# A change to a kernel

A Trainium2 kernel in raw Bass. Each change is traced through the code before it is run; then its result is given, and at the end why.

## The inputs

From the reference program:

~~~python
kernel_name = 'mk_gnn_preln_d4_gnn_r8_d1b5dc'
~~~

The reference program's inputs, by name, type and shape:

~~~text
x: float32 [384, 1024]
src: int32 [6144]
dst: int32 [6144]
edge_type_5: int32 [6144]
edge_type_8: int32 [6144]
edge_weight: float32 [6144]
L0_gnn_edge_type_weights: float32 [4]
L0_gnn_wq: float32 [1024, 1024]
L0_gnn_bq: float32 [1024]
L0_gnn_wk: float32 [1024, 1024]
L0_gnn_bk: float32 [1024]
L0_gnn_wv: float32 [1024, 1024]
L0_gnn_bv: float32 [1024]
L0_gnn_wiq: float32 [1024, 1024]
L0_gnn_biq: float32 [1024]
L0_gnn_wik: float32 [1024, 1024]
L0_gnn_bik: float32 [1024]
L0_gnn_wiv: float32 [1024, 1024]
L0_gnn_biv: float32 [1024]
L0_gnn_wo: float32 [1024, 1024]
L0_gnn_bo: float32 [1024]
L1_gnn_weight: float32 [8, 1024, 1024]
L1_gnn_root: float32 [1024, 1024]
L1_gnn_bias: float32 [1024]
L1_gnn_w_gate: float32 [2048, 1024]
L1_gnn_b_gate: float32 [1024]
L2_gnn_W_self0: float32 [1024, 1024]
L2_gnn_W_neigh0: float32 [1024, 1024]
L2_gnn_b0: float32 [1024]
L2_gnn_W_self1: float32 [1024, 1024]
L2_gnn_W_neigh1: float32 [1024, 1024]
L2_gnn_b1: float32 [1024]
L3_gnn_bias: float32 [1024]
~~~

## The kernel

This version passes the check below. Parts that the changes do not touch are left out, as marked.

~~~python
from contextlib import ExitStack
import concourse.bass as bass
from concourse import mybir
ALU = mybir.AluOpType
ACT = mybir.ActivationFunctionType
AX = mybir.AxisListType
F32 = mybir.dt.float32
F32R = mybir.dt.float32r
I32 = mybir.dt.int32
P = 128
RING = 4
EPS = 1e-5
# ... lines 13 to 23 left out
def build(nc, x, src, dst, et5, et8, ew, etw, wq, bq, wk, bk, wv, bv, wiq, biq, wik, bik, wiv, biv,
# ... lines 25 to 31 left out
    NT = N // P
# ... lines 33 to 42 left out
    with ctx:
        def sb(name, shape, dt, scope=ctx):
            return scope.enter_context(nc.sbuf_tensor(name, shape, dt))
        def sem(name):
            return ctx.enter_context(nc.semaphore(name))
        xres = sb("xres", [P, NT, D], F32)
        ident = sb("ident", [P, P], F32)
        ones_r = sb("ones_r", [P, P], F32R)
        total_r = sb("total_r", [P, NT, N], F32R)
        mask = sb("mask", [P, NT, N], F32)
        with ExitStack() as scope:
            sc_more = sb("sc_more", [P, 2, NT, N], F32, scope)
        rel_r = sb("rel_r", [P, 2, NT, N], F32R)
        rows_b = sb("rows_b", [P, RING, CHUNKS * P], F32)
        e_col = sb("e_col", [P, 4, EC], F32)
        spare_i = sb("spare_i", [P, 2, EC], I32)
        etw_b = sb("etw_b", [P, 4], F32)
        sp = sb("sp", [P, 6, 4], F32)
        spare = sb("spare", [P, 2, EC], F32)
        order = sb("order", [P, (2 * GROUP - 1) * P], F32)
        same = sb("same", [P, 2, GROUP * P], F32)
        met = sb("met", [P, 2, EC], F32)
        moved = sb("moved", [P, 3, EC], F32)
        picked = sb("picked", [P, 3, CHUNKS], F32)
        edge_val = sb("edge_val", [P, EC], F32)
        type_val = sb("type_val", [P, EC], F32)
        weight_sum = sb("weight_sum", [P, EC], F32)
        cell = sb("cell", [P, 3, EC], I32)
        brow = sb("brow", [P, D], F32)
        bcol = sb("bcol", [P, 6 * KT], F32)
        b_in = sb("b_in", [6 * KT, P], F32)
        stats = sb("stats", [P, NT, 2, 6], F32)
        mv = sb("mv", [P, NT, 2], F32)
        std = sb("std", [P, NT, 1], F32)
        rstd = sb("rstd", [P, NT, 1], F32)
        shift = sb("shift", [P, NT, 1], F32)
        epsc = sb("epsc", [P, 1], F32)
        unread = sb("unread", [P, 2], F32)
        raw = [sb(f"raw{i}", [P, D], F32) for i in range(RING)]
        whi_all = sb("whi_all", [P, RING, KT, P], F32R)
        wlo_all = sb("wlo_all", [P, RING, KT, P], F32R)
        whi = [whi_all[:, i, :, :] for i in range(RING)]
        wlo = [wlo_all[:, i, :, :] for i in range(RING)]
        wt = [xres[:, i, :] for i in range(2)]
        wt_tiles = [w.rearrange("p (c f o) -> p f c o", c=4, f=KT) for w in wt]
        whi_row = [w[:, :, :].rearrange("p k n -> p (k n)") for w in whi]
        wlo_row = [w[:, :, :].rearrange("p k n -> p (k n)") for w in wlo]
        graph_base = nc.sbuf_base
        with ExitStack() as scope:
            sb("left_over", [P, (3 * 2 * KT * N - NT * D)], F32, scope)
            h0 = sb("h0", [P, NT, D], F32, scope)
            e_in = sb("e_in", [EC, 4, P], I32, scope)
            e_row = sb("e_row", [EC, 4, P], F32, scope)
        with ExitStack() as scope:
            acts = sb("acts", [P, 4, 2, KT, N], F32R, scope)
        with ExitStack() as scope:
            sb("places_0_2", [P, 3, 2, KT, N], F32R, scope)
            pt = [sb(f"pt_{s}", [P, 2, NT, N], F32R, scope) for s in ("hi", "lo")]
            rinv_cols = sb("rinv_cols", [P, 2, NT, P], F32, scope)
            sb("rest_of_place_3", [P, 2 * KT * N - 4 * NT * N - 2 * NT * P], F32, scope)
            v_st = sb("v_st", [P, 2, 2, NT, P], F32R, scope)
            nmax = sb("nmax", [P, 4, NT], F32, scope)
            rsum = sb("rsum", [P, 4, NT], F32, scope)
# ... lines 106 to 113 left out
            sb("place_0", [P, 2, KT, N], F32R, scope)
            wo_t = [sb(f"wo_t_{s}", [P, RING, KT, P], F32R, scope) for s in ("hi", "lo")]
        with ExitStack() as scope:
            u = sb("u", [P, NT, D], F32, scope)
            h_row = [sb(f"h_row_{s}", [P, NT, D], F32R, scope) for s in ("hi", "lo")]
            mean_f = sb("mean_f", [P, 2, N], F32, scope)
            mean = [sb(f"mean_{s}", [P, 2, N], F32R, scope) for s in ("hi", "lo")]
            planes = sb("planes", [P, N], F32R, scope)
            inv = sb("inv", [P, N], F32, scope)
            w3 = [sb(f"w3_{s}", [P, NT, N], F32R, scope) for s in ("hi", "lo")]
            h = sb("h", [P, NT, D], F32, scope)
            h_t = [sb(f"h_t_{s}", [P, KT, N], F32R, scope) for s in ("hi", "lo")]
        tanh_u = rows_b[:, :, :].rearrange("p r c -> p (r c)").rearrange("p (t d) -> p t d", t=NT)
        u_t = [a[:, :, :].rearrange("p t d -> p (t d)").rearrange("p (k n) -> p k n", k=KT)
               for a in h_row]
        rows_d = nc.dram_tensor("rows_d", (2, E), F32, kind="Internal").ap()
        mask_d = nc.dram_tensor("mask_d", (N * N + GROUP * P, 1), F32, kind="Internal").ap()
        count_d = nc.dram_tensor("count_d", (R * N * N + GROUP * P, 1), F32, kind="Internal").ap()
        weight_d = nc.dram_tensor("weight_d", (N * N + GROUP * P, 1), F32, kind="Internal").ap()
        def plane(table, r):
            return table[r * N * N:(r + 1) * N * N, 0].rearrange("(t p n) -> p t n", p=P, n=N)
        ps = ctx.enter_context(nc.psum_tensor("ps", [P, 8, 512], F32))
        names = """x_in ends_in edges_in etw_in bcol_in brow_in out_stored
            rows_stored mask_based tables_zeroed weights_zeroed mask_in weight_in
            ident_made order_made spare_made zeros_made ones_made mask_base_made
            key_made edge_rows edges_turned edge_cols edges_moved met_made rows_free
            sp_max sp_exp sp_ln sp_made type_val_made weight_sums total_made
            start_turned start_hi start_lo bcol_made
            half_stats_made var_ready std_ready shift_ready h_ready
            turned turn_hi turn_lo
            tile_turned weight_turned w_hi w_lo w_used out_hi out_lo
            v_cleared v_made v_hi v_lo
            scores_ready scores_read exp_ready sum_inverted
            probs_turned pt_hi pt_lo pv_done spread_made spread_read pair_made pair_hi pair_lo last_lo
            y_made y_added x_biased
            row_hi row_lo agg_ready agg_read mean_hi mean_lo
            u_ready u_tanh gate_sum gate_product x_gated
            mid_ready x_based x_done w3_hi w3_lo out_based out_psum out_done
            vec_chain pool_chain sum_ready half_ready planes_made inv_made held_vec held_pool""".split()
        S = {n: sem(n) for n in names}
        raw_in = [sem(f"raw_in{i}") for i in range(RING)]
        rows_in = [sem(f"rows_in{i}") for i in range(RING)]
        mask_scattered = [sem(f"mask_scattered{q}") for q in range(GROUP)]
        counts_added = [sem(f"counts_added{q}") for q in range(GROUP)]
        weights_added = [sem(f"weights_added{q}") for q in range(GROUP)]
        rel_in = [sem(f"rel_in{i}") for i in range(2)]
        x_part = [sem(f"x_part{nt}") for nt in range(NT)]
        x_half = sem("x_half")
        v_staged = [sem(f"v_staged_{s}") for s in ("even", "odd")]
        T_WO = 6 * KT
        V_UNITS = NT * KT // 2
        V_COLS = 2 * P
        V_BANK = (0, 1, 6, 7)
        ROWS = P // 2
        WO_BANK = (0, 2, 0, 2, 4, 6, 4, 6)
        T_ROOT = 7 * KT
        T_REL = T_ROOT + KT
# ... lines 171 to 215 left out
        def _(sp_):
# ... lines 217 to 336 left out
        def _(pe):
            def turn_edges():
                pe.wait_ge(S["edge_rows"], 1)
                for f in range(4):
                    mm = pe.transpose(ps[:, 2, P + EC * f:P + EC * f + EC], e_row[:, f, :], ident[0:EC, 0:EC])
                mm.then_inc(S["edges_turned"], 1)
            def turn_two(y, source, f):
                need(pe, S["turn_lo"], y)
                for i in range(2):
                    for nt in range(NT):
                        mm = pe.transpose(ps[:, 6 + i, P * nt:P * nt + P],
                                          source[:, nt, P * (f + i):P * (f + i) + P], ident[:, :])
                mm.then_inc(S["turned"], 2)
            def turn_tile(y, source, nt, blocks=FIRST):
                need(pe, S["turn_lo"], y - 1)
                for k in range(blocks):
                    mm = pe.transpose(ps[:, 6 + y % 2, P * k:P * k + P],
                                      source[:, nt, P * k:P * k + P], ident[:, :])
                mm.then_inc(S["turned"], 1)
            def turn_output(j):
# ... lines 357 to 364 left out
                    pe.wait_ge(S["pair_made"], H // 2)
                    pe.wait_ge(S["spread_read"], H // 2)
                if j > 5:
                    pe.wait_ge(S["w_lo"], T_WO + j - 1)
                for k in range(KT):
                    for f in range(2):
                        rows = slice(ROWS * f, ROWS * f + ROWS)
                        mm = pe.transpose(ps[:, WO_BANK[j] + f, ROWS * k:ROWS * k + ROWS],
                                          raw[j % RING][rows, P * k:P * k + P], ident[rows, rows])
                mm.then_inc(S["weight_turned"], 1)
            def column_tile(g, j, a, ready=None):
                pe.wait_ge(S["w_lo"], g * KT + (j + 1))
                i = 0
                for k in range(KT):
                    if ready:
                        ready(k)
                    for stationary, moving in ((whi, 0), (whi, 1), (wlo, 0)):
                        mm = pe.matmul(ps[:, j % 2, 0:N], stationary[j % RING][:, k, :],
                                       acts[:, a, moving, k, :], start=i == 0, stop=i == 3 * KT - 1)
                        i += 1
                mm.then_inc(S["w_used"], 1)
            pe.wait_ge(S["ident_made"], 2)
            for n, (nt, k0, k1) in enumerate(START):
                pe.wait_ge(S["h_ready"], n + 1)
                for k in range(k0, k1):
                    mm = pe.transpose(ps[:, 2 + 2 * nt + k // 4, P * (k % 4):P * (k % 4) + P],
                                      h0[:, nt, P * k:P * k + P], ident[:, :])
                mm.then_inc(S["start_turned"], 1)
            pe.wait_ge(S["start_lo"], 1)
            turn_edges()
            pe.wait_ge(S["bcol_in"], 16 * 6)
            pe.transpose(ps[:, 2, 0:6 * KT], b_in[:, :], ident[0:6 * KT, 0:6 * KT]).then_inc(S["bcol_made"], 1)
            def turned_at(k):
                n = 1 + min(n for n, (nt, k0, k1) in enumerate(START) if nt == NT - 1 and k < k1)
                if k == 0 or n > 1 + min(n for n, (nt, k0, k1) in enumerate(START) if nt == NT - 1 and k - 1 < k1):
                    pe.wait_ge(S["start_lo"], n)
            def eight_tiles(g, a, first=0, ready=None):
                for j in range(first, KT):
                    pe.wait_ge(S["out_lo"], g * KT + (j - 1 + O_CREDIT))
                    column_tile(g, j, a, ready if j == 0 else None)
            def value_unit(g, n):
                half, nt = divmod(n, NT)
                if nt == 0:
                    pe.wait_ge(S["w_lo"], g * KT + 2 * half + 2)
                if n < 2:
                    pe.wait_ge(S["out_lo"], g * KT + n - 1 + O_CREDIT)
                elif n >= len(V_BANK):
                    pe.wait_ge(S["v_lo"], n - len(V_BANK) + 1)
                slots = slice(2 * half % RING, 2 * half % RING + 2)
                for k in range(KT):
                    for a, weight in ((0, whi_all), (0, wlo_all), (1, whi_all)):
                        mm = pe.matmul(ps[:, V_BANK[n % 4], 0:V_COLS].rearrange("p (j o) -> p j o", j=2),
                                       acts[:, 3, a, k, P * nt:P * nt + P], weight[:, slots, k, :],
                                       start=k == 0 and a == 0 and weight is whi_all, stop=k == KT - 1 and a == 1)
                if nt < NT - 1:
                    mm.then_inc(S["v_made"], 1)
                else:
                    mm.then_inc(S["w_used"], 2)
            def scores(pair, nt):
# ... lines 424 to 441 left out
            def turn_probs(o, m):
# ... lines 443 to 447 left out
                for nt in range(NT):
                    mm = pe.transpose(ps[:, 4 + (o * NT + m) % 2, P * nt:P * nt + P],
                                      sc[o % 4][:, nt, P * m:P * m + P], ident[:, :])
# ... lines 451 to 466 left out
            def spread_sums(pair):
# ... lines 468 to 472 left out
                for nt in range(NT):
                    mm = pe.transpose(ps[:, 7, P * nt:P * nt + P], rinv_cols[:, pair % 2, nt, :], ident[:, :])
# ... lines 475 to 547 left out
            def first_tile(nt):
                pe.wait_ge(S["h_ready"], H_ALL[0] + nt + 1)
# ... lines 550 to 630 left out
            def own_product(t0, y0, source, q, edges, ready, ahead, bank_free=None):
# ... lines 632 to 634 left out
                def unit(nt):
                    pe.wait_ge(S["h_ready"], h0 + nt + 1)
                    turn_tile(y0 + nt, source, nt)
                for nt in range(NT):
# ... lines 639 to 641 left out
                    for k in range(FIRST):
# ... lines 643 to 648 left out
                        if nt == NT - 1 and k == 0:
                            pe.wait_ge(S["h_ready"], H_ALL[max(q - R + 1, 0) + 1])
# ... lines 651 to 703 left out
            def first_of(q, y0, at):
                def between(nt, n):
                    if (nt, n) in at:
                        if at[nt, n] == 0:
                            pe.wait_ge(S["agg_read"], (KT + 1) * (R + q - 1))
                        pe.wait_ge(S["h_ready"], H_ALL[q] + at[nt, n] + 1)
# ... lines 710 to 716 left out
            own_product(T_S0, Y_H2, h, R, total_r, lambda: None, 1)
            last_relation(R, T_N0, total_r, first_of(2, Y_MID, {(NT - 1, 0): 0, (NT - 1, 1): 1}))
            own_product(T_S1, Y_MID, h, R + 1, total_r, lambda: None, 2)
            def first_turned(nt, n):
                pe.wait_ge(S["agg_read"], (KT + 1) * (R + 2))
                pe.wait_ge(S["h_ready"], H_ALL[3] + 1)
                turn_tile(Y_H3, h, 0, NT)
            last_relation(R + 1, T_N1, total_r, first_turned, True)
            pe.wait_ge(S["h_ready"], H_ALL[3] + 2)
            turn_tile(Y_H3 + 1, h, 1, NT)
            pe.wait_ge(S["w3_lo"], 1)
            for nt in range(NT):
                for a, w in ((0, 0), (0, 1), (1, 0)):
                    if w == 0:
                        pe.wait_ge(S["turn_lo" if a else "turn_hi"], Y_H3 + nt + 1)
                    for k in range(NT):
                        mm = pe.matmul(ps[:, nt, 0:N], h_t[a][:, k, P * nt:P * nt + P], w3[w][:, k, :],
                                       start=k == 0 and a == w, stop=k == NT - 1 and a == 1)
                mm.then_inc(S["out_psum"], 1)
                if nt == 1:
                    pe.wait_ge(S["h_ready"], H_ALL[3] + 3)
                    turn_tile(Y_H3 + 2, h, 2, NT)
        @block.scalar
        def _(act):
            for f, field in enumerate((src, dst, et8, et5)):
                act.dma_start(e_in[:, f, :], field.rearrange("(c p) -> c p", p=P))\
                   .then_inc(S["ends_in" if f < 2 else "edges_in"], 16)
            act.wait_ge(S["ones_made"], 1)
            act.activation(std[:, 0, :], epsc[:, :], ACT.Sqrt).then_inc(S["ones_made"], 1)
            act.dma_start(etw_b[:, :], etw.partition_broadcast(P)).then_inc(S["etw_in"], 16)
            def norm_std(n, nt):
                act.wait_ge(S["var_ready"], NT * n + nt + 1)
                act.activation(std[:, nt, :], mv[:, nt, 1:2], ACT.Sqrt, bias=epsc[:, 0:1]).then_inc(S["std_ready"], 1)
            def norm_relu(n, nt, target, parts):
                act.wait_ge(S["shift_ready"], NT * n + nt + 1)
                for part in parts:
                    act.activation(target[:, nt, part], xres[:, nt, part], ACT.Relu, bias=shift[:, nt, :],
                                   scale=rstd[:, nt, :]).then_inc(S["h_ready"], 1)
            def two_high(y, target):
                act.wait_ge(S["turned"], y + 2)
                act.activation(target, ps[:, 6:8, 0:N], ACT.Copy).then_inc(S["turn_hi"], 2)
            def tile_turned_high(y, nt, blocks=FIRST, function=ACT.Copy):
                act.wait_ge(S["turned"], y + 1)
                act.activation(h_t[0][:, 0:blocks, P * nt:P * nt + P],
                               ps[:, 6 + y % 2, 0:P * blocks].rearrange("p (k n) -> p k n", n=P), function)\
                   .then_inc(S["turn_hi"], 1)
            def norm_relu_0(nt, k0, k1):
                act.wait_ge(S["shift_ready"], nt + 1)
                act.activation(h0[:, nt, :].rearrange("p (f b i) -> p b f i", f=KT, b=4)[:, :, k0:k1],
                               xres[:, nt, :].rearrange("p (b f i) -> p b f i", f=KT, b=4)[:, :, k0:k1],
                               ACT.Relu, bias=shift[:, nt, :], scale=rstd[:, nt, :]).then_inc(S["h_ready"], 1)
            def start_high(n):
                nt, k0, k1 = START[n]
                act.wait_ge(S["start_turned"], n + 1)
                act.activation(acts[:, 0, 0, k0:k1, P * nt:P * nt + P], start_block(nt, k0, k1),
                               ACT.Copy if nt < NT - 1 else ACT.Relu).then_inc(S["start_hi"], 1)
            HALVES = [slice(0, HALF), slice(HALF, D)]
            def tile_high(g, j):
                act.wait_ge(S["tile_turned"], g * KT + (j + 1))
                act.wait_ge(S["w_used"], g * KT + (j + 1))
                act.activation(whi[j % RING][:, :, :].rearrange("p f (c o) -> p f c o", c=4), wt_tiles[j % 2],
                               ACT.Copy).then_inc(S["w_hi"], 1)
            def column_high(j):
                act.wait_ge(S["weight_turned"], j + 1)
                if j < RING:
                    act.wait_ge(S["w_used"], T_WO + (j + 1))
                b = WO_BANK[j]
                target = whi[j] if j < RING else wo_t[0][:, j - RING, :, :]
                act.activation(target.rearrange("p k (f n) -> p k f n", f=2),
                               ps[:, b:b + 2, :].rearrange("p f (k n) -> p k f n", n=ROWS), ACT.Copy)\
                   .then_inc(S["w_hi"], 1)
            def row_high(t, slot, use, used=None):
                act.wait_ge(raw_in[slot], use)
                act.wait_ge(S["w_used"], t + 1 if used is None else used)
                act.activation(whi_row[slot], raw[slot][:, :], ACT.Copy).then_inc(S["w_hi"], 1)
            def row_high_at(t, used=None):
                row_high(t, t % RING, use_of_slot(t // KT, t % KT), used)
            act.wait_ge(S["ones_made"], 3)
            norm_std(0, 0)
            norm_relu_0(*START[0])
            norm_std(0, 1)
            norm_relu_0(*START[1])
            norm_std(0, 2)
            start_high(0)
            tile_high(0, 0)
            start_high(1)
            start_high(2)
            start_high(3)
            tile_high(0, 1)
            act.wait_ge(S["sp_max"], 1)
            act.activation(sp[:, 3, :], sp[:, 2, :], ACT.Exp, scale=-1.0).then_inc(S["sp_exp"], 1)
            act.wait_ge(S["sp_exp"], 1)
            act.activation(sp[:, 4, :], sp[:, 3, :], ACT.Ln, bias=1.0).then_inc(S["sp_ln"], 1)
            act.activation(ones_r[:, :], same[:, 0, 0:P], ACT.Copy).then_inc(S["ones_made"], 1)
            act.wait_ge(S["bcol_made"], 1)
            act.wait_ge(S["edge_cols"], 1)
            act.activation(bcol[:, :], ps[:, 2, 0:6 * KT], ACT.Copy).then_inc(S["bcol_made"], 1)
            act.wait_ge(S["bcol_made"], 2)
            def eight_tiles(g, a):
                for j in range(KT):
                    tile_high(g, j + 2)
                    act.wait_ge(S["w_used"], g * KT + (j + 1 + W_CREDIT))
                    act.activation(acts[:, a, 0, j, :], ps[:, j % 2, 0:N], ACT.Identity,
                                   bias=bcol[:, bass.ds(g * KT + j, 1)]).then_inc(S["out_hi"], 1)
            def v_high(g, n):
                half, nt = divmod(n, NT)
                if nt < NT - 1:
                    act.wait_ge(S["v_made"], (NT - 1) * half + nt + 1)
                else:
                    act.wait_ge(S["w_used"], g * KT + 2 * half + 2 + W_CREDIT)
                act.activation(v_rows[:, 0, nt, V_COLS * half:V_COLS * half + V_COLS], ps[:, V_BANK[n % 4], 0:V_COLS],
                               ACT.Copy).then_inc(S["v_hi"], 1)
# ... lines 829 to 833 left out
            def exp(o, nt):
                act.wait_ge(S["scores_read"], 6 * (o // 2) + 2 * nt + o % 2 + 1)
                act.activation(sc[o % 4][:, nt, :], sc[o % 4][:, nt, :], ACT.Exp, scale=-1.0,
                               bias=nmax[:, o % 4, nt:nt + 1],
                               accum_out=rsum[:, o % 4, nt:nt + 1]).then_inc(S["exp_ready"], 1)
            def value_tiles(g):
                for n in range(V_UNITS):
# ... lines 841 to 843 left out
                    if n == 6:
                        act.activation(unread[:, 0:1], epsc[:, :], ACT.Exp)
# ... lines 846 to 862 left out
            def pair_high(pair):
                act.wait_ge(S["pair_made"], pair + 1)
                act.activation(acts[:, 0, 0, pair, :], o_f[:, pair, :], ACT.Identity,
                               bias=bcol[:, 5 * KT + pair:5 * KT + pair + 1]).then_inc(S["pair_hi"], 1)
# ... lines 867 to 873 left out
                    exp(e + 2, 0)
                    exp(o + 2, 0)
                if not more:
                    column_high(0)
                    column_high(1)
                probs_high(e, 2)
                if more:
                    exp(e + 2, 1)
                    exp(o + 2, 1)
                if more:
                    read_spread(pair)
                probs_high(o, 0)
                if more:
                    exp(e + 2, 2)
                else:
                    read_spread(pair)
                    column_high(2)
                probs_high(o, 1)
                if more:
                    exp(o + 2, 2)
                probs_high(o, 2)
                if not more:
                    column_high(3)
                if pair:
                    pair_high(pair - 1)
            act.wait_ge(S["probs_turned"], H * NT)
            act.dma_start(xres[:, :, :], x.rearrange("(t p) d -> p t d", p=P)).then_inc(S["x_in"], 16)
            pair_high(H // 2 - 1)
            act.activation(unread[:, 1:2], epsc[:, :], ACT.Sqrt)
            for j in range(RING, KT):
                column_high(j)
            for s in range(RING):
                row_high_at(T_ROOT + s, T_WO + RING + W_CREDIT)
            def bias_row(b, last_use, count):
                act.wait_ge(S[last_use], count)
                act.dma_start(brow[:, :], b.partition_broadcast(P)).then_inc(S["brow_in"], 16)
            def row_parts(n):
                for nt in range(NT):
                    act.wait_ge(S["h_ready"], H_ALL[n + 1])
                    if n == 1:
                        act.wait_ge(S["w_used"], T_S0 + W_CREDIT)
                    if n == 2:
                        act.wait_ge(S["agg_ready"], (KT + 1) * (R + 1))
                    act.activation(h_row[0][:, nt, :], h[:, nt, :], ACT.Copy).then_inc(S["row_hi"], 1)
            def mean_high(q, k):
                act.wait_ge(S["agg_read"], q * (KT + 1) + (k + 2))
                act.activation(mean_of(q, k, 0)[:, 0, :], sums_of(q, k), ACT.Copy).then_inc(S["mean_hi"], 1)
            def own_product(n, t0, q):
                rest = (Y_H1, Y_H2, Y_MID)[n] + NT - FIRST
                two_high(rest + FIRST, h_t[0][:, FIRST:FIRST + 2, :])
                row_high_at(t0 + FIRST)
                row_high_at(t0 + FIRST + 1)
                row_high_at(t0 + FIRST + 2)
                row_high_at(t0 + FIRST + 3)
                row_parts(n)
                two_high(rest + FIRST + 2, h_t[0][:, FIRST + 2:KT, :])
                row_high_at(t0 + KT)
                row_high_at(t0 + KT + 1)
                mean_high(q, 0)
            def relation(q, t0, last, more=True):
                for k in range(KT):
                    if isinstance(t0, int):
                        if t0 + k + 2 < T_END:
                            row_high_at(t0 + k + 2)
                    else:
                        row_high(t0 + (k + 2), (k + 2) % RING, use_of_slot(q + T_REL // KT, k + 2))
                    if k < KT - 1:
                        act.wait_ge(S["w_used"], t0 + (k + W_CREDIT))
                        mean_high(q, k + 1)
                if not last:
                    act.wait_ge(S["w_used"], t0 + (KT - 1 + W_CREDIT))
                    mean_high(q + 1, 0)
            def last_relation(q, t0, more):
                for k in range(KT - 1):
                    if k < KT - 2:
                        row_high_at(t0 + k + 2)
                    act.wait_ge(S["w_used"], t0 + (k - 1 + W_CREDIT))
                    mean_high(q, k + 1)
                if more:
                    row_high_at(t0 + KT)
            bias_row(bias1, "x_biased", NT)
            FIRST_HALF, SECOND_HALF = HALVES[:1], HALVES[1:]
            norm_std(1, 0)
            norm_relu(1, 0, h, FIRST_HALF)
            tile_turned_high(Y_H1, 0)
            norm_std(1, 1)
            norm_relu(1, 1, h, FIRST_HALF)
            tile_turned_high(Y_H1 + 1, 1)
            norm_std(1, 2)
            norm_relu(1, 2, h, FIRST_HALF)
            tile_turned_high(Y_H1 + 2, 2)
            for nt in range(NT):
                norm_relu(1, nt, h, SECOND_HALF)
            own_product(0, T_ROOT, 0)
            with act.Fori(0, R - 1) as r:
                relation(r, T_REL + r * KT, False)
            relation(R - 1, T_REL + (R - 1) * KT, True)
            for k in range(KT):
                row_high_at(T_GX + k + 2)
                if k % 2 == 0:
                    two_high(Y_U + k, u_t[0][:, k:k + 2, :])
                if k == 0:
                    bias_row(b_gate, "u_ready", 2 * NT)
                    act.wait_ge(S["weight_sums"], EC + S_CREDIT)
                elif k <= NT:
                    act.activation(tanh_u[:, k - 1, :], u[:, k - 1, :], ACT.Tanh).then_inc(S["u_tanh"], 1)
            for k in range(KT - 2):
                row_high_at(T_GU + k + 2)
            bias_row(b0, "gate_sum", NT)
            norm_std(2, 0)
            norm_relu(2, 0, h, FIRST_HALF)
            row_high_at(T_S0)
            row_high_at(T_S0 + 1)
            tile_turned_high(Y_H2, 0)
            row_high_at(T_S0 + 2)
            norm_std(2, 1)
            row_high_at(T_S0 + 3)
            norm_relu(2, 1, h, FIRST_HALF)
            tile_turned_high(Y_H2 + 1, 1)
            norm_std(2, 2)
            norm_relu(2, 2, h, FIRST_HALF)
            tile_turned_high(Y_H2 + 2, 2)
            for nt in range(NT):
                norm_relu(2, nt, h, SECOND_HALF)
            own_product(1, T_S0, R)
            last_relation(R, T_N0, True)
            def mid_relu(nt, f):
                half = HALVES[f]
                act.wait_ge(S["mid_ready"], 2 * nt + f + 1)
                act.activation(h[:, nt, half], h[:, nt, half], ACT.Relu).then_inc(S["h_ready"], 1)
            mid_relu(0, 0)
            mid_relu(1, 0)
            tile_turned_high(Y_MID, 0)
            row_high_at(T_S1 + 1)
            row_high_at(T_S1 + 2)
            tile_turned_high(Y_MID + 1, 1)
            mid_relu(2, 0)
            row_high_at(T_S1 + 3)
            tile_turned_high(Y_MID + 2, 2)
            for nt in range(NT):
                mid_relu(nt, 1)
            bias_row(b1, "mid_ready", 2 * NT)
            own_product(2, T_S1, R + 1)
            act.wait_ge(S["weight_in"], 16)
            act.activation(w3[0][:, :, :], mask[:, :, :], ACT.Copy).then_inc(S["w3_hi"], 1)
            last_relation(R + 1, T_N1, False)
            bias_row(bias3, "x_based", NT)
            FIRST_THIRD = [slice(0, N)]
            norm_std(3, 0)
            norm_relu(3, 0, h, FIRST_THIRD)
            tile_turned_high(Y_H3, 0, NT)
            norm_std(3, 1)
            norm_relu(3, 1, h, FIRST_THIRD)
            tile_turned_high(Y_H3 + 1, 1, NT)
            norm_std(3, 2)
            tile_turned_high(Y_H3 + 2, 2, NT, ACT.Relu)
        @block.vector
        def _(dve):
            link = Chain(dve, S["vec_chain"])
            dve.sem_inc(S["w_used"], W_CREDIT)
            dve.sem_inc(S["out_lo"], O_CREDIT)
            dve.sem_inc(S["mean_lo"], 1)
            dve.sem_inc(S["weight_sums"], S_CREDIT)
            dve.memset(epsc[:, :], EPS).then_inc(S["ones_made"], 1)
            dve.memset(same[:, 0, :], 1.0).then_inc(S["ones_made"], 1)
            def half_stats(nt, f):
                dve.bn_stats(stats[:, nt, f, :], xres[:, nt, HALF * f:HALF * f + HALF]).then_inc(S["half_stats_made"], 1)
            def var_of(n, nt):
                dve.wait_ge(S["half_stats_made"], 2 * NT * n + (NT + nt + 1 if n == 1 else 2 * nt + 2))
                dve.bn_aggr(mv[:, nt, :], stats[:, nt, :, :].rearrange("p a b -> p (a b)")).then_inc(S["var_ready"], 1)
            def norm_stats(n, nt):
                half_stats(nt, 0)
                half_stats(nt, 1)
                var_of(n, nt)
            def norm_shift(n, nt):
                dve.wait_ge(S["std_ready"], NT * n + nt + 1)
                link(dve.reciprocal(rstd[:, nt, :], std[:, nt, :]))
                dve.tensor_scalar(shift[:, nt, :], mv[:, nt, 0:1], rstd[:, nt, :], -1.0, ALU.mult, ALU.mult)\
                   .then_inc(S["shift_ready"], 1)
            def edge_keys():
                dve.wait_ge(S["ends_in"], 16 * 2)
                dve.scalar_tensor_tensor(e_row[:, KEY, :], e_in[:, 0, :], float(N), e_in[:, 1, :], ALU.mult, ALU.add)\
                   .then_inc(S["key_made"], 1)
                dve.scalar_tensor_tensor(e_row[:, KEY_T, :], e_in[:, 1, :], float(N), e_in[:, 0, :], ALU.mult, ALU.add)
            def edge_types():
                dve.wait_ge(S["edges_in"], 16 * 2)
                dve.tensor_copy(e_row[:, TYPE, :], e_in[:, 3, :])
                dve.wait_ge(S["key_made"], 1)
                dve.scalar_tensor_tensor(e_row[:, REL_KEY, :], e_in[:, 2, :], float(N * N), e_row[:, KEY, :],
                                         ALU.mult, ALU.add).then_inc(S["edge_rows"], 1)
            def start_norm(nt, k0, k1):
                dve.wait_ge(S["shift_ready"], nt + 1)
                dve.tensor_scalar(h0[:, nt, :].rearrange("p (f b i) -> p b f i", f=KT, b=4)[:, :, k0:k1],
                                  xres[:, nt, :].rearrange("p (b f i) -> p b f i", f=KT, b=4)[:, :, k0:k1],
                                  rstd[:, nt, :], shift[:, nt, :], ALU.mult, ALU.add).then_inc(S["h_ready"], 1)
            dve.wait_ge(x_half, 16)
            half_stats(0, 0)
            dve.wait_ge(x_part[0], 16)
            half_stats(0, 1)
            var_of(0, 0)
            edge_keys()
            dve.wait_ge(x_part[1], 16)
            half_stats(1, 0)
            norm_shift(0, 0)
            half_stats(1, 1)
            var_of(0, 1)
# ... lines 1080 to 1084 left out
            def meet(n):
# ... lines 1086 to 1091 left out
                dve.scalar_tensor_tensor(same[:, n % 2, :], rows_b[:, s % RING, cols],
                                         e_col[:, KEY + f, c:c + 1], order[:, later], ALU.is_equal, ALU.mult,
# ... lines 1094 to 1133 left out
            dve.wait_ge(S["h_ready"], 1)
# ... lines 1135 to 1148 left out
            link(dve.tensor_scalar(sp[:, 0, :], etw_b[:, :], 0.0, None, ALU.max))
            link(dve.tensor_scalar(sp[:, 1, :], etw_b[:, :], -1.0, None, ALU.mult))
            dve.tensor_tensor(sp[:, 2, :], etw_b[:, :], sp[:, 1, :], ALU.max).then_inc(S["sp_max"], 1)
            dve.wait_ge(S["h_ready"], len(START))
# ... lines 1153 to 1157 left out
            link(dve.tensor_tensor(sp[:, 5, :], sp[:, 0, :], sp[:, 4, :], ALU.add))
            dve.tensor_scalar(sp[:, 5, :], sp[:, 5, :], 1.0 / SCALE, None, ALU.mult).then_inc(S["sp_made"], 1)
# ... lines 1160 to 1162 left out
            for nt in range(NT):
                block_of = mask[:, nt, P * nt:P * nt + P]
                dve.scalar_tensor_tensor(block_of, ident[:, :], sp[:, 5, 3:4], block_of, ALU.mult, ALU.add)\
                   .then_inc(S["mask_base_made"], 1)
            dve.wait_ge(S["order_made"], 2)
            dve.wait_ge(S["ones_made"], 4)
# ... lines 1169 to 1172 left out
            def eight_tiles(g, a):
                for j in range(KT):
# ... lines 1175 to 1179 left out
                    dve.scalar_tensor_tensor(acts[:, a, 1, j, :], ps[:, j % 2, 0:N], bcol[:, bass.ds(g * KT + j, 1)],
                                             acts[:, a, 0, j, :].bitcast(F32), ALU.add, ALU.subtract)\
# ... lines 1182 to 1192 left out
            def score_max(o, nt):
# ... lines 1194 to 1196 left out
                dve.tensor_tensor_reduce(sc[o % 4][:, nt, :], ps[:, score_bank(o // 2, nt) + o % 2, 0:N], mask[:, nt, :],
                                         -SCALE, 3e38, ALU.add, ALU.min, nmax[:, o % 4, nt:nt + 1])\
                   .then_inc(S["scores_read"], 1)
            def invert_sums(o):
# ... lines 1201 to 1207 left out
                link(dve.reciprocal(inverse, rsum[:, o % 4, :]))
# ... lines 1209 to 1239 left out
            def make_pair(pair):
                dve.wait_ge(S["spread_read"], pair + 1)
                dve.wait_ge(S["pv_done"], 2 * pair + 2)
                dve.tensor_tensor(o_f[:, pair, :], ps[:, 6, 0:N], o_f[:, pair, :], ALU.mult)\
# ... lines 1244 to 1278 left out
            def last_pair_low(pair):
                dve.wait_ge(S["pair_hi"], pair + 1)
                dve.scalar_tensor_tensor(acts[:, 0, 1, pair, :], o_f[:, pair, :], bcol[:, 5 * KT + pair:5 * KT + pair + 1],
                                         acts[:, 0, 0, pair, :].bitcast(F32), ALU.add, ALU.subtract)\
# ... lines 1283 to 1288 left out
            def add_bo(nt):
                dve.tensor_tensor(xres[:, nt, :], xres[:, nt, :], brow[:, :], ALU.add).then_inc(S["x_biased"], 1)
            def add_y(f, nt):
# ... lines 1292 to 1296 left out
                dve.tensor_tensor(xres[:, nt, half], xres[:, nt, half], ps[:, NT * f + nt, :], ALU.add)\
# ... lines 1298 to 1317 left out
            def read_sums(q, k):
                dve.wait_ge(S["agg_ready"], q * (KT + 1) + (k + 2))
                need(dve, S["mean_lo"], q * KT + k)
                dve.tensor_tensor(sums_of(q, k), ps[:, 7 - k % 2, 0:N], inv[:, :], ALU.mult)\
                   .then_inc(S["agg_read"], 1)
            def read_counts(q):
# ... lines 1324 to 1327 left out
                dve.reciprocal(inv[:, :], inv[:, :]).then_inc(S["inv_made"], 1)
# ... lines 1329 to 1341 left out
            def sum_weights(r, i, j):
# ... lines 1343 to 1348 left out
                cols, _ = others(j)
                dve.scalar_tensor_tensor(same[:, j % 2, :], rows_b[:, 2 * i, cols], e_col[:, KEY, col],
                                         rows_b[:, 2 * i + 1, cols], ALU.is_equal, ALU.mult,
# ... lines 1352 to 1399 left out
            def add_bias(n, t_last, target, done, tiles=range(NT)):
                for nt in tiles:
                    sum_of(n, t_last, nt)
                    for f in range(2):
                        half = slice(HALF * f, HALF * f + HALF)
                        dve.tensor_tensor(target[:, nt, half], ps[:, 2 * nt + f, :], brow[:, half], ALU.add)\
# ... lines 1406 to 1414 left out
            def gate_of(nt):
                sum_of(1, T_S0 - 1, nt)
                dve.wait_ge(S["gate_sum"], nt + 1)
                for f in range(2):
                    half = slice(HALF * f, HALF * f + HALF)
                    dve.tensor_tensor(h[:, nt, half], ps[:, 2 * nt + f, :], tanh_u[:, nt, half], ALU.mult)\
                       .then_inc(S["gate_product"], 1)
            def add_gated(nt):
                for f in range(2):
                    half = slice(HALF * f, HALF * f + HALF)
                    dve.wait_ge(S["gate_product"], 2 * nt + f + 1)
                    dve.tensor_tensor(xres[:, nt, half], xres[:, nt, half], h[:, nt, half], ALU.add)\
# ... lines 1427 to 1468 left out
            def add_half(nt, f):
                half = slice(HALF * f, HALF * f + HALF)
                dve.tensor_tensor(xres[:, nt, half], xres[:, nt, half], ps[:, 2 * nt + f, :], ALU.add)\
# ... lines 1472 to 1493 left out
            dve.wait_ge(S["shift_ready"], NT * 4)
            dve.tensor_scalar(h[:, NT - 1, 0:N], xres[:, NT - 1, 0:N], rstd[:, NT - 1, :], shift[:, NT - 1, :],
                              ALU.mult, ALU.add).then_inc(S["h_ready"], 1)
# ... lines 1497 to 1502 left out
            for nt in range(NT):
                dve.wait_ge(S["out_psum"], nt + 1)
                dve.wait_ge(S["out_based"], nt + 1)
                dve.tensor_tensor(u[:, nt, 0:N], u[:, nt, 0:N], ps[:, nt, 0:N], ALU.add).then_inc(S["out_done"], 1)
        @block.gpsimd
        def _(pool):
            link = Chain(pool, S["pool_chain"])
            pool.memset(ident[:, :], 0.0).then_inc(S["ident_made"], 1)
            pool.wait_ge(S["ident_made"], 1)
            pool.affine_select(out=ident[:, :], in_=ident[:, :], compare_op=ALU.not_equal, fill=1.0, base=0,
# ... lines 1513 to 1524 left out
            for i in range(2):
                link(pool.iota(spare_i[:, i, :], pattern=[[0, EC // GROUP], [P, GROUP]],
                               base=(1, R)[i] * N * N, channel_multiplier=1))
            link(pool.tensor_copy(spare[:, :, :], spare_i[:, :, :]))
            link(pool.memset(mask[:, :, :], MASKED / SCALE))
# ... lines 1530 to 1536 left out
            for i, (f, of) in enumerate(((KEY, 0), (REL_KEY, 1), (KEY_T, 0))):
                link(pool.tensor_tensor(moved[:, i, :], e_col[:, f, :], spare[:, of, :], ALU.subtract))
            pool.wait_ge(S["sp_made"], 1)
            link(pool.tensor_scalar(type_val[:, :], e_col[:, TYPE, :], 0.0, sp[:, 5, 3:4], ALU.is_equal, ALU.mult))
            for t in range(1, 5):
                link(pool.tensor_scalar(edge_val[:, :], e_col[:, TYPE, :], float(t), sp[:, 5, t - 1:t],
                                        ALU.is_equal, ALU.mult))
                link(pool.tensor_tensor(type_val[:, :], type_val[:, :], edge_val[:, :], ALU.add))
            def cells(i, f, piece):
                cs = slice(piece * CHUNKS, (piece + 1) * CHUNKS)
                pool.wait_ge(S["met_made"], f * EC + (piece + 1) * CHUNKS)
                link(pool.tensor_scalar(picked[:, i, :], met[:, f, cs], LATER, None, ALU.is_lt))
                link(pool.tensor_tensor(picked[:, i, :], picked[:, i, :], moved[:, i, cs], ALU.mult))
                link(pool.tensor_tensor(picked[:, i, :], picked[:, i, :], spare[:, i % 2, cs], ALU.add))
                link(pool.tensor_copy(cell[:, i, cs], picked[:, i, :]))
# ... lines 1552 to 1558 left out
            def add_counts(c):
# ... lines 1560 to 1565 left out
                pool.indirect_dma_start(count_d, bass.IndirectOffsetOnAxis(ap=cell[:, 1, c:c + 1], axis=0),
                                        met[:, 1, c:c + 1], None, compute_op=ALU.add)\
# ... lines 1568 to 1575 left out
            def pair_low(pair):
                pool.wait_ge(S["pair_hi"], pair + 1)
                link(pool.tensor_tensor(o_f[:, pair, :], o_f[:, pair, :], acts[:, 0, 0, pair, :].bitcast(F32),
                                        ALU.subtract))
                pool.tensor_scalar(acts[:, 0, 1, pair, :], o_f[:, pair, :], bcol[:, 5 * KT + pair:5 * KT + pair + 1],
                                   None, ALU.add).then_inc(S["pair_lo"], 1)
# ... lines 1582 to 1597 left out
            def count_in(r, nt):
# ... lines 1599 to 1603 left out
                pool.tensor_tensor(total_r[:, nt, :], total_r[:, nt, :].bitcast(F32),
                                   rel_r[:, r % 2, nt, :].bitcast(F32), ALU.add).then_inc(S["total_made"], 1)
            def add_weights(c):
# ... lines 1607 to 1611 left out
                pool.indirect_dma_start(weight_d, bass.IndirectOffsetOnAxis(ap=cell[:, 2, c:c + 1], axis=0),
                                        weight_sum[:, c:c + 1], None, compute_op=ALU.add)\
                    .then_inc(weights_added[c % GROUP], 16)
            def sum_planes(q, counts):
                if q:
                    pool.wait_ge(S["agg_ready"], (q - 1) * (KT + 1) + 1)
                link(pool.tensor_tensor(planes[:, :], counts[:, 0, :].bitcast(F32), counts[:, 1, :].bitcast(F32), ALU.add))
                pool.tensor_tensor(planes[:, :], planes[:, :].bitcast(F32), counts[:, 2, :].bitcast(F32), ALU.add)\
# ... lines 1620 to 1642 left out
            for nt in range(NT):
                link(pool.tensor_tensor(xres[:, nt, :], xres[:, nt, :], h[:, nt, :], ALU.add))
            pool.wait_ge(S["brow_in"], 16 * 3)
            for nt in range(NT):
                pool.wait_ge(S["u_tanh"], nt + 1)
                link(pool.tensor_tensor(tanh_u[:, nt, :], tanh_u[:, nt, :], h[:, nt, :], ALU.subtract))
                link(pool.tensor_tensor(h[:, nt, :], tanh_u[:, nt, :], brow[:, :], ALU.mult))
                pool.tensor_tensor(xres[:, nt, :], xres[:, nt, :], h[:, nt, :], ALU.add).then_inc(S["gate_sum"], 1)
# ... lines 1651 to 1655 left out
            for k in range(KT):
                mean_low(R + 1, k)
                if 1 <= k <= NT:
                    pool.tensor_tensor(xres[:, k - 1, :], xres[:, k - 1, :], brow[:, :], ALU.add)\
                        .then_inc(S["x_based"], 1)
            pool.wait_ge(S["brow_in"], 16 * 6)
            for nt in range(NT):
                pool.wait_ge(S["x_done"], 2 * nt + 2)
                pool.tensor_tensor(u[:, nt, :], xres[:, nt, :], brow[:, :], ALU.add).then_inc(S["out_based"], 1)
# ... lines 1665 to 1686 left out
~~~

## The check

Each version is built for the chip and then run in the instruction-level simulator with its race detector on. The run must end, and the outputs must be finite and agree with the reference within bounds. A version can fail by a data race, a semaphore race, a deadlock, NaN or inf, wrong values, a read of memory that it has not written, or a refusal by the build. The simulator fills memory that was never written with NaN and refuses most reads of bytes that still belong to an earlier tile. The race detector takes semaphore waits and drains, with what follows from them, as order. Queue order serves between TensorE's matmuls and transposes, except in the row-tile case below; on another engine it does not order a compute instruction's write after an earlier compute instruction's read, whatever the distance. It also counts as data races, when nothing orders them, two engines on one PSUM bank and 32-partition quadrant, reads included; two matmuls from different row tiles of one tiling mode into one bank and quadrant; and two Pool instructions in which different Q7 cores both read or both write the same 16 partitions, the cores being counted from each operand's start partition. A wait on an engine's compute instruction covers its earlier compute instructions. Most reads of SBUF or PSUM bytes last written under another tensor's name are refused, padding included.

## Change 1, to the kernel above

~~~diff
--- before.py
+++ after.py
@@ -73,7 +73,6 @@
         b_in = sb("b_in", [6 * KT, P], F32)
         stats = sb("stats", [P, NT, 2, 6], F32)
         mv = sb("mv", [P, NT, 2], F32)
-        std = sb("std", [P, NT, 1], F32)
         rstd = sb("rstd", [P, NT, 1], F32)
         shift = sb("shift", [P, NT, 1], F32)
         epsc = sb("epsc", [P, 1], F32)
@@ -139,7 +138,7 @@
             key_made edge_rows edges_turned edge_cols edges_moved met_made rows_free
             sp_max sp_exp sp_ln sp_made type_val_made weight_sums total_made
             start_turned start_hi start_lo bcol_made
-            half_stats_made var_ready std_ready shift_ready h_ready
+            half_stats_made var_ready shift_ready h_ready
             turned turn_hi turn_lo
             tile_turned weight_turned w_hi w_lo w_used out_hi out_lo
             v_cleared v_made v_hi v_lo
@@ -742,11 +741,8 @@
                 act.dma_start(e_in[:, f, :], field.rearrange("(c p) -> c p", p=P))\
                    .then_inc(S["ends_in" if f < 2 else "edges_in"], 16)
             act.wait_ge(S["ones_made"], 1)
-            act.activation(std[:, 0, :], epsc[:, :], ACT.Sqrt).then_inc(S["ones_made"], 1)
+            act.activation(unread[:, 0:1], epsc[:, :], ACT.Relu).then_inc(S["ones_made"], 1)
             act.dma_start(etw_b[:, :], etw.partition_broadcast(P)).then_inc(S["etw_in"], 16)
-            def norm_std(n, nt):
-                act.wait_ge(S["var_ready"], NT * n + nt + 1)
-                act.activation(std[:, nt, :], mv[:, nt, 1:2], ACT.Sqrt, bias=epsc[:, 0:1]).then_inc(S["std_ready"], 1)
             def norm_relu(n, nt, target, parts):
                 act.wait_ge(S["shift_ready"], NT * n + nt + 1)
                 for part in parts:
@@ -792,11 +788,8 @@
             def row_high_at(t, used=None):
                 row_high(t, t % RING, use_of_slot(t // KT, t % KT), used)
             act.wait_ge(S["ones_made"], 3)
-            norm_std(0, 0)
             norm_relu_0(*START[0])
-            norm_std(0, 1)
             norm_relu_0(*START[1])
-            norm_std(0, 2)
             start_high(0)
             tile_high(0, 0)
             start_high(1)
@@ -899,7 +892,6 @@
             act.wait_ge(S["probs_turned"], H * NT)
             act.dma_start(xres[:, :, :], x.rearrange("(t p) d -> p t d", p=P)).then_inc(S["x_in"], 16)
             pair_high(H // 2 - 1)
-            act.activation(unread[:, 1:2], epsc[:, :], ACT.Sqrt)
             for j in range(RING, KT):
                 column_high(j)
             for s in range(RING):
@@ -953,13 +945,10 @@
                     row_high_at(t0 + KT)
             bias_row(bias1, "x_biased", NT)
             FIRST_HALF, SECOND_HALF = HALVES[:1], HALVES[1:]
-            norm_std(1, 0)
             norm_relu(1, 0, h, FIRST_HALF)
             tile_turned_high(Y_H1, 0)
-            norm_std(1, 1)
             norm_relu(1, 1, h, FIRST_HALF)
             tile_turned_high(Y_H1 + 1, 1)
-            norm_std(1, 2)
             norm_relu(1, 2, h, FIRST_HALF)
             tile_turned_high(Y_H1 + 2, 2)
             for nt in range(NT):
@@ -980,17 +969,14 @@
             for k in range(KT - 2):
                 row_high_at(T_GU + k + 2)
             bias_row(b0, "gate_sum", NT)
-            norm_std(2, 0)
             norm_relu(2, 0, h, FIRST_HALF)
             row_high_at(T_S0)
             row_high_at(T_S0 + 1)
             tile_turned_high(Y_H2, 0)
             row_high_at(T_S0 + 2)
-            norm_std(2, 1)
             row_high_at(T_S0 + 3)
             norm_relu(2, 1, h, FIRST_HALF)
             tile_turned_high(Y_H2 + 1, 1)
-            norm_std(2, 2)
             norm_relu(2, 2, h, FIRST_HALF)
             tile_turned_high(Y_H2 + 2, 2)
             for nt in range(NT):
@@ -1019,13 +1005,10 @@
             last_relation(R + 1, T_N1, False)
             bias_row(bias3, "x_based", NT)
             FIRST_THIRD = [slice(0, N)]
-            norm_std(3, 0)
             norm_relu(3, 0, h, FIRST_THIRD)
             tile_turned_high(Y_H3, 0, NT)
-            norm_std(3, 1)
             norm_relu(3, 1, h, FIRST_THIRD)
             tile_turned_high(Y_H3 + 1, 1, NT)
-            norm_std(3, 2)
             tile_turned_high(Y_H3 + 2, 2, NT, ACT.Relu)
         @block.vector
         def _(dve):
@@ -1046,8 +1029,8 @@
                 half_stats(nt, 1)
                 var_of(n, nt)
             def norm_shift(n, nt):
-                dve.wait_ge(S["std_ready"], NT * n + nt + 1)
-                link(dve.reciprocal(rstd[:, nt, :], std[:, nt, :]))
+                dve.wait_ge(S["var_ready"], NT * n + nt + 1)
+                link(dve.tensor_scalar(rstd[:, nt, :], mv[:, nt, 1:2], EPS, -0.5, ALU.add, ALU.mult))
                 dve.tensor_scalar(shift[:, nt, :], mv[:, nt, 0:1], rstd[:, nt, :], -1.0, ALU.mult, ALU.mult)\
                    .then_inc(S["shift_ready"], 1)
             def edge_keys():
~~~

### Trace

1. The diff, in order.
 - `std` `[P, NT, 1]` is dropped from SBUF, 4·NT bytes per partition.
 - `std_ready` leaves the name list.
 - The ScalarE warm-up writes `unread[:, 0:1]` by `ACT.Relu` instead of `std[:, 0, :]` by `ACT.Sqrt`, still incrementing `ones_made`.
 - `norm_std` and its calls for n = 0 to 3 are removed, with their waits on `var_ready`.
 - The write of `unread[:, 1:2]` by `ACT.Sqrt` is removed.
 - `norm_shift` on VectorE waits on `var_ready` and forms `rstd` from `mv[:, nt, 1:2]` by `ALU.add` and `ALU.mult`, with scalars `EPS` and `-0.5`.

2. Space and names. The total falls. Printed users of `std` were the warm-up, `norm_std` and the reciprocal; all three are gone. `std_ready` was incremented in `norm_std` and awaited in `norm_shift`; both are gone. The left-out lines cannot be searched for further uses. `unread` is `[P, 2]`, so column 0 exists.

3. Does the warm-up still count correctly? VectorE increments `ones_made` for `epsc`, then for `same`. ScalarE waits for 1, reads `epsc`, and gives the third increment. Its later `wait_ge(S["ones_made"], 3)` needs all three, as in the old count. The fourth still comes from `ones_r`. The write of `unread[:, 0:1]` is complete at the wait for 3, so the later `act.activation(unread[:, 0:1], epsc[:, :], ACT.Exp)` is ordered after it. Nothing reads `unread` in the printed lines.

4. Can `norm_shift` deadlock? For (0, 0): `var_of(0, 0)` runs `bn_aggr` and brings `var_ready` to 1; then come `edge_keys()`, `half_stats(1, 0)`, and `norm_shift(0, 0)` waiting for 0+0+1 = 1. For n = 1, nt = 1 with NT = 3, the wait is 5, given by the fifth `var_of`. For n = 3, nt = 2 it is 12, and 4·3 = 12 calls increment it. The later call sites are partly left out, but the old path also needed `var_ready` at that same value before `std_ready` could rise. VectorE therefore waits on no later event than before. ScalarE has only lost waits. `shift_ready` still reaches 12 for the last `dve.wait_ge(S["shift_ready"], NT * 4)`.

5. Read after write on VectorE. The Trainium skill's VectorE page warns that the automatic DRAIN after each op does not make a same-engine read after write safe, so a wait or an explicit drain is needed. `mv` is guarded by the new wait on `var_ready`. `rstd` is written under `link(...)`, the same wrapper that held the old reciprocal before the shift instruction; the body of `Chain` is left out. `shift` then increments `shift_ready`, which ScalarE awaits before reading both `rstd` and `shift`.

6. The lost back edge deserves a question: can `rstd[:, nt]` for n+1 be overwritten while ScalarE still reads it for n? Formerly `norm_std(n + 1, nt)` stood on ScalarE after those reads, so `std_ready` covered them.
 - From 0 to 1: the reads by `norm_relu_0` increment `h_ready`, and VectorE has `dve.wait_ge(S["h_ready"], len(START))` long before norm 1.
 - From 1 to 2: ScalarE's `SECOND_HALF` reads precede its Tanh instructions. Pool waits on `u_tanh` before incrementing `gate_sum`, and `gate_of` waits on `gate_sum`; `add_gated` follows with the sums that norm 2 measures.
 - From 2 to 3: ScalarE passes the second halves of norm 2 before `mid_relu` and the later `row_high` work. PE needs that work for the closing products, whose sums feed `add_half` before norm 3.
 The last chain passes through left-out waits of `sum_of` and the weight tiles, but the data dependence is visible. Within one norm, different nt use different columns.

7. Other accesses that `std_ready` may have ordered. `mv` is no longer read by ScalarE, which removes a cross-engine reader. Its next `bn_aggr` follows VectorE's own `shift` instruction, whose completion ScalarE awaited through `shift_ready` for its activation; the loops above carry that back. The final VectorE write `h[:, NT - 1, 0:N]` formerly followed ScalarE's `norm_std(3, 2)`. ScalarE's reads of `h` in `row_parts(2)` precede its later `mean_high` and `row_high_at` work, on which the PE sums before norm 3 depend. No open access appears in the printed lines.

8. Operand legality. `rstd` and `mv` are fp32 SBUF `[P, 1]` operands, with two immediates and two ALU operations. The neighbouring shift instruction uses two operations likewise. No TensorE or PSUM rule is involved.

9. Now the arithmetic. The old pair was `ACT.Sqrt` with `bias=epsc`, then `reciprocal`, giving 1/sqrt(var + 1e-5). The new line is `dve.tensor_scalar(rstd[:, nt, :], mv[:, nt, 1:2], EPS, -0.5, ALU.add, ALU.mult)`, giving (var + 1e-5) · (−0.5). The second operation multiplies; it does not raise to the power −0.5. For var = 1.0 the old value is 0.999995 and the new one is −0.500005. For var = 4.0 they are 0.5 and −2.0. For var = 0.25 they are 2.0 and −0.125. The sign is wrong for every positive variance.

10. Does anything downstream cancel the sign? `shift` = mean · rstd · (−1), so `norm_relu` computes relu(rstd · (x − mean)). With var = 1, mean = 0 and x = 2, the old result is 2 and the new one is relu(−1) = 0. For x = −2, the old is 0 and the new is 1. Relu therefore keeps the opposite elements, at another magnitude. `start_norm` and the final VectorE normalisation use the same `rstd`, followed by `ACT.Relu` in `start_high` and `tile_turned_high`. All four norms are affected, and norm 3 feeds the output product with `w3` directly, so a residual path cannot hide the error.

11. Could the error become NaN or inf first? The new `rstd` is finite for finite variance and has no division. The softmax still takes its bias from `nmax`, so the largest exponent is 0 and `rsum` stays positive. `inv` comes from counts, which are unaffected. The new factor grows with variance, so h grows roughly as the cube of the spread, but four norms from moderate inputs stay far below fp32's limit unless the weights are large. The drawn inputs are not printed, which leaves a small doubt.

12. Weighing. Synchronisation closes on the printed chains, with the `rstd` overwrite between norms the riskiest access; a race through left-out waits is only possible. The multiplication in place of an inverse square root is certain on every schedule and shows at the comparison. The forecast is a run that ends with finite outputs far from the reference.

Verdict before the run: it gives wrong values (chance of passing: 2 in 100).

### Result

The version failed with a semaphore race.

~~~text
SemaphoreRace: DVE (I-6721) increments semaphore 140:h_ready from 2 to 3 and is not ordered after PE (I-985)'s wait for it >= 2, which can be met by Activation (I-5509) (incremented it to 2) and also by this update: on hardware the wait may pass after either.
~~~

## Trying a fix

The message has DVE I-6721 raising h_ready from 2 to 3 unordered with PE I-985's wait for 2, which Activation I-5509 satisfies. ScalarE adds the first two counts through norm_relu_0; start_norm likely adds the third. The removed norm_std(0, 2) followed norm_relu_0(*START[1]), so std_ready held VectorE behind count 2. Now norm_shift awaits only var_ready. The final VectorE increment likewise lost norm_std(3, 2), which followed norm_relu(3, 1). The repair puts waits for the preceding counts at both increments; waiting there restores the order without std_ready and leaves the shifts free. Separately, step 9's fault remains hidden: -0.5 with ALU.mult scales the variance instead of raising it to a power, so the second operation must be ALU.pow.

~~~diff
--- before.py
+++ after.py
@@ -1031,5 +1031,5 @@
             def norm_shift(n, nt):
                 dve.wait_ge(S["var_ready"], NT * n + nt + 1)
-                link(dve.tensor_scalar(rstd[:, nt, :], mv[:, nt, 1:2], EPS, -0.5, ALU.add, ALU.mult))
+                link(dve.tensor_scalar(rstd[:, nt, :], mv[:, nt, 1:2], EPS, -0.5, ALU.add, ALU.pow))
                 dve.tensor_scalar(shift[:, nt, :], mv[:, nt, 0:1], rstd[:, nt, :], -1.0, ALU.mult, ALU.mult)\
                    .then_inc(S["shift_ready"], 1)
@@ -1047,4 +1047,5 @@
             def start_norm(nt, k0, k1):
                 dve.wait_ge(S["shift_ready"], nt + 1)
+                dve.wait_ge(S["h_ready"], 2)
                 dve.tensor_scalar(h0[:, nt, :].rearrange("p (f b i) -> p b f i", f=KT, b=4)[:, :, k0:k1],
                                   xres[:, nt, :].rearrange("p (b f i) -> p b f i", f=KT, b=4)[:, :, k0:k1],
@@ -1476,4 +1477,5 @@
             norm_shift(3, NT - 1)
             dve.wait_ge(S["shift_ready"], NT * 4)
+            dve.wait_ge(S["h_ready"], H_ALL[3] + 2)
             dve.tensor_scalar(h[:, NT - 1, 0:N], xres[:, NT - 1, 0:N], rstd[:, NT - 1, :], shift[:, NT - 1, :],
                               ALU.mult, ALU.add).then_inc(S["h_ready"], 1)
~~~

Both VectorE increments of h_ready now follow the two ScalarE increments before them, so neither can satisfy an earlier wait. The old std_ready chain required the same events, so a deadlock is unlikely provided start_norm serves only tiles after START[1]. The power gives the inverse square root. Risks are support for ALU.pow, the left-out calls, and a further data race that the removed chain used to cover. A pass is more likely than not. Chance of passing: 77 in 100.

The patched version was refused by the build.

~~~text
DOES NOT COMPILE: (TensorScalarPtr: I-6698)Source Kernel "kernel:"File "kernel.py",line 1033 [INTERNAL_ERROR] [NCC_IXCG864] ISA check failed
 6# 0x0000561CA0AD359B in bin/walrus_driver
[cut]
~~~

### A second try, on top of the first

The first patch fell short: the build stops before simulation, so the run neither confirms nor refutes the h_ready repair. The message is cut, but names TensorScalarPtr I-6698 at line 1033 and NCC_IXCG864, an ISA check. Counting from the diff's hunk at 1029, line 1033 is norm_shift's tensor_scalar with ALU.pow, so the pair ALU.add, ALU.pow in this form is likely what VectorE is refused. The repair must supply 1/sqrt(var + EPS) from accepted operations without bringing back std or std_ready. Starting at s = (v + 1)/2, repeating s = (s + v/s)/2 converges to sqrt(v) for any positive v; a final reciprocal gives rstd. The shift column can hold 1/s before its real value, and link orders each dependent step.

~~~diff
--- before.py
+++ after.py
@@ -1031,5 +1031,12 @@
             def norm_shift(n, nt):
                 dve.wait_ge(S["var_ready"], NT * n + nt + 1)
-                link(dve.tensor_scalar(rstd[:, nt, :], mv[:, nt, 1:2], EPS, -0.5, ALU.add, ALU.pow))
+                link(dve.tensor_scalar(mv[:, nt, 1:2], mv[:, nt, 1:2], EPS, None, ALU.add))
+                link(dve.tensor_scalar(rstd[:, nt, :], mv[:, nt, 1:2], 0.5, 0.5, ALU.mult, ALU.add))
+                for _step in range(14):
+                    link(dve.reciprocal(shift[:, nt, :], rstd[:, nt, :]))
+                    link(dve.scalar_tensor_tensor(rstd[:, nt, :], shift[:, nt, :], mv[:, nt, 1:2], rstd[:, nt, :],
+                                                  ALU.mult, ALU.add))
+                    link(dve.tensor_scalar(rstd[:, nt, :], rstd[:, nt, :], 0.5, None, ALU.mult))
+                link(dve.reciprocal(rstd[:, nt, :], rstd[:, nt, :]))
                 dve.tensor_scalar(shift[:, nt, :], mv[:, nt, 0:1], rstd[:, nt, :], -1.0, ALU.mult, ALU.mult)\
                    .then_inc(S["shift_ready"], 1)
~~~

Every operation has a printed counterpart that the build accepts, and fourteen rounds reach fp32 accuracy for variances from 1e-5 to about 4e6. The two h_ready waits stay. New risks are several hundred more vec_chain increments, an earlier write of shift against ScalarE's previous reads, which rstd's own overwrite already faces, and a data race that the lost std_ready edge covered. No deadlock is added. Those left-out chains keep the forecast moderate. Chance of passing: 72 in 100.

The patched version passed the check.

The run bears out the two `h_ready` waits and the iterated inverse square root together; neither was run alone, nor on a chip. The message names only the increment from 2 to 3; it does not show that the final VectorE increment needs its wait too. The patch cures both faults and keeps `std` and `std_ready` out, but gives up the single `rstd` instruction for 45 linked ones. Its wait in `start_norm` relies on left-out calls. With the kept `shift_ready` waits, it asks for no later h values than before the change.

## Why change 1 failed

A wait is safe from an increment that it did not count when that increment is ordered after the wait or after the increments that it counted. The message and the check's semaphore-race rule decide the case. What protected these lines was ScalarE's queue order together with the `std_ready` wait in `norm_shift`, since a wait on an engine's compute instruction covers its earlier compute instructions. The printed `dve.wait_ge(S["h_ready"], 1)` covers at most START[0].

The second fault is arithmetic: `ALU.mult` by −0.5 takes no root. The cure must also be an operation that the build accepts; with `ALU.pow` that line was refused.

A chip could be harmed: engines synchronise only through semaphores, per the Trainium skill's architecture overview, so PE could transpose START[1]'s `h0` before it is written (not run). The wrong `rstd` would spoil the result anyway.

The trace in hindsight. Step 4 holds, but its scope was too small. It asked only about deadlock, and found that "VectorE therefore waits on no later event than before". Waiting on an earlier event was the danger. Steps 6 and 7 did look for order that `std_ready` had carried, but only for data, never for counts. Step 12's "Synchronisation closes on the printed chains" assumed that each `h_ready` value still had one meaning.

The printed code shows otherwise: both `norm_relu_0` and `start_norm` end in `.then_inc(S["h_ready"], 1)`, and PE waits for each value in turn. Step 6 even cited the wait for `len(START)`, which comes too late to order the third increment. Step 7 looked at the final VectorE write of `h[:, NT - 1, 0:N]`, but not at the count it raises. Its closing "No open access appears in the printed lines" was false: PE's transposes read `h0` behind a wait for 2 that could now pass before START[1]'s write.

Steps 9 and 10 are right in arithmetic. No run of the multiplication reached the comparison, so step 12's forecast of a run that ends was wrong. The patched version takes a true inverse square root on VectorE and agrees with the reference. The `rstd` overwrite that step 12 called the riskiest access raised no race there.

To carry over. When a change removes a cross-engine handshake, list every semaphore that more than one engine increments. For each wait on an intermediate value, check that every increment it does not count is still ordered after the wait or after the increments that it counts.
